# A change to a kernel

A Trainium2 kernel in raw Bass. Each change is traced through the code before it is run; then its result is given, and at the end why.

## The inputs

From the reference program:

~~~python
kernel_name = 'mk_xattn_seq_d1_seqx_r4_0c7efa'
~~~

The reference program's inputs, by name, type and shape:

~~~text
x: float32 [32, 100, 320]
ctx_768: float32 [32, 361, 192]
L0_xattn_n1_g: float32 [320]
L0_xattn_n1_b: float32 [320]
L0_xattn_q1: float32 [320, 320]
L0_xattn_k1: float32 [320, 320]
L0_xattn_v1: float32 [320, 320]
L0_xattn_o1_w: float32 [320, 320]
L0_xattn_o1_b: float32 [320]
L0_xattn_n2_g: float32 [320]
L0_xattn_n2_b: float32 [320]
L0_xattn_q2: float32 [320, 320]
L0_xattn_k2: float32 [192, 320]
L0_xattn_v2: float32 [192, 320]
L0_xattn_o2_w: float32 [320, 320]
L0_xattn_o2_b: float32 [320]
L0_xattn_n3_g: float32 [320]
L0_xattn_n3_b: float32 [320]
L0_xattn_ff_w1: float32 [320, 2560]
L0_xattn_ff_b1: float32 [2560]
L0_xattn_ff_w2: float32 [1280, 320]
L0_xattn_ff_b2: float32 [320]
~~~

## The kernel

This version passes the check below. Parts that the changes do not touch are left out, as marked.

~~~python
from contextlib import ExitStack
import concourse.bass as bass
from concourse import mybir
F32 = mybir.dt.float32
F32R = mybir.dt.float32r
BF16 = mybir.dt.bfloat16
ALU = mybir.AluOpType
ACT = mybir.ActivationFunctionType
AX_X = mybir.AxisListType.X
B, N, D = 32, 100, 320
H, DH = 20, 16
J, C = 361, 192
FF = 1280
EPS = 1e-5
SCALE = DH ** -0.5
P = 128
U = 2
NT = B // U
SL = 6
KS = SL * DH
KM = KS + 3
# ... lines 22 to 29 stand in the diff
HC = H // QH
XB = [(0, 3), (3, HC)]
STEPS = {"first": [(None, 0)], "body": [(0, 1), (1, 0)], "last": [(0, 1), (1, None)]}
NW = 3
# ... lines 34 to 50 stand in the diff
def pv_jobs(x, s):
    return ([] if s is None else [(1, s, g) for g in range(G)]) + ([] if x is None else [(2, x, g) for g in range(G)])
class Plan:
    def __init__(self, name):
        def over(jobs):
            return [job for x, s in STEPS[name] for job in jobs(x, s)]
        self.name = name
        self.work, self.score, self.exp, self.pv = over(work_jobs), over(score_jobs), over(exp_jobs), over(pv_jobs)
        self.work_at = {job: (i % NW, i // NW) for i, job in enumerate(self.work)}
        self.score_at = {job: (i % 2, i // 2) for i, job in enumerate(self.score)}
        self.exp_at = {job: i for i, job in enumerate(self.exp)}
    def on_work(self, k):
        return sum(1 for b, _ in self.work_at.values() if b == k)
    def ahead(self, of_self, u):
        return int(self.name == "body" and of_self and u == 0)
    def pv_before(self, job):
        i = self.exp_at[job] - NPT
        return self.pv.index(self.exp[i][:3]) + 1 if i >= 0 else 0
FIRST, BODY, LAST = Plan("first"), Plan("body"), Plan("last")
class When:
    def __init__(self, plan, t, ahead=0):
# ... lines 72 to 77 stand in the diff
    return [(0, P, 0, w[0:P]), (0, 64, 1, w[P:C]), (64, P, 1, w[P:C])]
def build(nc, x, ctxT, n1_g, n1_b, q1, k1, v1, o1_w, o1_b, n2_g, n2_b, q2, k2, v2, o2_w, o2_b,
          n3_g, n3_b, ff_w1, ff_b1, ff_w2, ff_b2, out):
    x2_dram = nc.dram_tensor("x2_dram", [B * N, D], F32).ap()
    attention_phase(nc, x, ctxT, n1_g, n1_b, (q1, k1, v1), o1_w, o1_b, n2_g, n2_b, q2, k2, v2, o2_w, o2_b,
                    x2_dram.rearrange("(b n) d -> b n d", n=N))
    feed_forward_phase(nc, x2_dram, n3_g, n3_b, ff_w1, ff_b1, ff_w2, ff_b2, out.rearrange("b n d -> (b n) d"))
def attention_phase(nc, x, ctxT, n1_g, n1_b, qkv1, o1_w, o1_b, n2_g, n2_b, q2, k2, v2, o2_w, o2_b, x2_dram):
    with ExitStack() as ctx:
        def sb(name, shape, dt=F32):
            return ctx.enter_context(nc.sbuf_tensor(name, shape, dt))
        names = {"q1": (qkv1[0], 3), "k1": (qkv1[1], 3), "v1": (qkv1[2], 3), "kc": (k2, 2), "vc": (v2, 2),
                 "o1": (o1_w, 3), "q2": (q2, 3), "o2": (o2_w, 3)}
        whi = {k: sb(f"w_{k}_hi", [P, kt, D], F32R) for k, (_, kt) in names.items()}
# ... lines 92 to 135 left out
        xin = two("xin", [N, D])
        x1 = two("x1", [N, D])
# ... lines 138 to 157 left out
        vc = two("vc", [JT[2][1], 3, H, D1])
# ... lines 159 to 168 left out
        score = [ctx.enter_context(nc.psum_tensor(f"score{i}", [P, 512], F32)) for i in range(2)]
# ... lines 170 to 172 left out
        def sem(name, per, first=0):
            s = ctx.enter_context(nc.semaphore(name))
            PER[s], START[s] = per, first
            return s
        def shared(name, count):
            s = sem(name, count(BODY), 1)
            BEFORE[s] = count(FIRST)
# ... lines 180 to 183 left out
        def sem2(name, per, first=0):
            return [sem(f"{name}{u}", per, first) for u in range(U)]
        x_landed, ctx_landed, x2_stored = sem2("x_landed", 16), sem2("ctx_landed", 48), sem2("x2_stored", 16, 16)
        ones_set = sem("ones_set", 0)
        stats_made = sem2("stats_made", 2)
        h_made = sem2("h_made", 2)
        lo_made = sem2("lo_made", 4, 4)
        rest_q_made, rest_k_made, rest_c_made = sem2("rest_q_made", 2, 2), sem2("rest_k_made", 1, 1), sem2("rest_c_made", 3, 3)
        qT_made = sem2("qT_made", 4, 4)
        max_made = sem2("max_made", G + H, G + H)
        mT_made = sem2("mT_made", 4, 4)
        o_normed = sem2("o_normed", 4, 4)
        x1_made, x2_made = sem2("x1_made", 1, 1), sem2("x2_made", 1, 1)
# ... lines 197 to 203 left out
        pv_copied = sem2("pv_copied", 2, 2)
        v_made, vc_made = sem2("v_made", 1, 1), sem2("vc_made", 3, 3)
        kT_made = sem2("kT_made", 2, 2)
        kcT_made = sem2("kcT_made", H // 2, H // 2)
        probs_made = shared("probs_made", lambda plan: len(plan.exp))
        work_ready = [shared(f"work_ready{k}", lambda plan: plan.on_work(k)) for k in range(NW)]
        score_ready = [shared(f"score_ready{k}", lambda plan: len(plan.score) // 2) for k in range(2)]
        exp_ready = [shared(f"exp_ready{k}", lambda plan: len(plan.exp) // 2) for k in range(2)]
        pv_made = shared("pv_made", lambda plan: len(plan.pv))
        dve_step = shared("dve_step", lambda plan: DVE_STEPS[plan.name])
        pool_step = shared("pool_step", lambda plan: POOL_STEPS[plan.name])
        def at(w, s, n):
            if s not in BEFORE:
                return w.t * PER[s] + (w.ahead * PER[s] + START[s] + n)
            if w.plan is FIRST:
                return START[s] + n
            return w.t * PER[s] + (START[s] + BEFORE[s] + n)
        def emptied(w, job, back=0):
            kind, u, i = job
            s, n = {
                "h1": (lo_made[u], 1), "o1t": (lo_made[u], 2), "h2": (lo_made[u], 3), "o2t": (lo_made[u], 4),
                "q1": (rest_q_made[u], 1), "q2": (rest_q_made[u], 2), "k1": (rest_k_made[u], 1),
                "v1": (v_made[u], 1), "kc": (rest_c_made[u], i + 1), "vc": (vc_made[u], i + 1),
                "q1t": (qT_made[u], i + 1), "q2t": (qT_made[u], i + 3), "k1t": (kT_made[u], i + 1),
                "kct": (kcT_made[u], i + 1), "m1t": (mT_made[u], i + 1), "m2t": (mT_made[u], i + 3),
                "o1x": (o_normed[u], i + 1), "o2x": (o_normed[u], i + 3),
                "o1": (x1_made[u], 1), "o2": (x2_made[u], 1),
            }[kind]
            plan = BODY if back else w.plan
            return s, at(When(w.plan, w.t, plan.ahead(kind not in OF_CROSS, u) - back), s, n)
        def wbank(w, job):
            return work[w.plan.work_at[job][0]]
        def wbank16(w, job):
            return wbank(w, job)[:, :].bitcast(BF16)
        def filled(w, job):
            k, n = w.plan.work_at[job]
            return work_ready[k], at(w, work_ready[k], n + 1)
        def q_slots(stack, part):
            return {0: stack[:, :, 0:4:3, :], 1: stack[:, :, 1:5:3, :], 2: stack[:, :, 2, :],
                    "last": stack[:, :, 5, :]}[part]
# ... lines 244 to 251 left out
        def _(sp):
            def load(b, u):
                sp.dma_start(xin[u][:], x[b]).then_inc(x_landed[u], 16)
# ... lines 255 to 263 left out
            with sp.Fori(0, NT - 1) as t:
                now = When(BODY, t)
                for u in range(U):
# ... lines 267 to 269 left out
                    sp.wait_ge(h_made[u], at(now, h_made[u], 1))
                    load(t * U + (U + u), u)
                for u in range(U):
                    sp.wait_ge(x2_made[u], at(now, x2_made[u], 1))
                    sp.dma_start(x2_dram[t * U + u], x2[u][:]).then_inc(x2_stored[u], 16)
            now = When(LAST, NT - 1)
            for u in range(U):
                sp.wait_ge(x2_made[u], at(now, x2_made[u], 1))
# ... lines 278 to 281 left out
        def _(pe):
            filling = [0]
            def fill(w, job):
                assert w.plan.work[filling[0]] == job, (w.plan.work[filling[0]], job)
                filling[0] = (filling[0] + 1) % len(w.plan.work)
                k, n = w.plan.work_at[job]
                if n:
                    pe.wait_ge(*emptied(w, w.plan.work[(n - 1) * NW + k]))
                elif w.plan is not FIRST:
                    pe.wait_ge(*emptied(w, BODY.work[(BODY.on_work(k) - 1) * NW + k], back=1))
            def done(w, ins, job):
                ins.then_inc(work_ready[w.plan.work_at[job][0]], 1)
            def transpose_features(w, job, u):
                fill(w, job)
                for k in range(3):
                    mm = pe.transpose(wbank(w, job)[:, k * N:(k + 1) * N], h[u][:, k * P:(k + 1) * P], identf[0:N, 0:N])
                done(w, mm, job)
            def project(w, job, u, weight, n):
                fill(w, job)
                dst, a, b = wbank(w, job)[0:N, 0:D], t_hi[u], t_lo[u]
                pe.wait_ge(hi_made[u], at(w, hi_made[u], n))
                pe.matmul(dst, a[:, 0, :], whi[weight][:, 0, :], start=True, stop=False)
                pe.matmul(dst, a[:, 0, :], wlo[weight][:, 0, :], start=False, stop=False)
                pe.matmul(dst, a[:, 1, :], whi[weight][:, 1, :], start=False, stop=False)
                pe.matmul(dst, a[:, 1, :], wlo[weight][:, 1, :], start=False, stop=False)
                pe.wait_ge(lo_made[u], at(w, lo_made[u], n))
                pe.matmul(dst, b[:, 0, :], whi[weight][:, 0, :], start=False, stop=False)
                pe.matmul(dst, b[:, 1, :], whi[weight][:, 1, :], start=False, stop=False)
                pe.matmul(dst, a[:, 2, :], whi[weight][:, 2, :], start=False, stop=False)
                done(w, pe.matmul(dst, a[:, 2, :], wlo[weight][:, 2, :], start=False, stop=True), job)
            def project_context(w, u, i):
                pe.wait_ge(ctx_split[u], at(w, ctx_split[u], 1))
                j0, n = JT[i]
                hi0, lo0, last = ctx_hi[:, 0, j0:j0 + n], ctx_lo[:, j0:j0 + n], ctx_hi[:, 1, j0:j0 + n]
                for weight in ("kc", "vc"):
# ... lines 317 to 322 left out
                    pe.matmul(dst, last, whi[weight][:, 1, :], start=False, stop=False)
                    done(w, pe.matmul(dst, last, wlo[weight][:, 1, :], start=False, stop=True), job)
# ... lines 325 to 332 left out
            def transpose_context_stack(w, u, i):
                job = ("kct", u, i)
# ... lines 335 to 340 left out
            def score_bank(w, job):
                n, back, plan = w.plan.score.index(job) - 2, 0, w.plan
                if n < 0:
                    if plan is FIRST:
                        return
                    n, back, plan = n + len(BODY.score), 1, BODY
                a, u, i = plan.score[n]
                before = When(w.plan, w.t, plan.ahead(a == 1, u) - back)
                pe.wait_ge(max_made[u], at(before, max_made[u], (a - 1) * G + i + 1))
            def self_scores(w, u, g):
                k = w.plan.score_at[1, u, g][0]
                score_bank(w, (1, u, g))
                for i in range(HG):
                    hd = g * HG + i
                    mm = pe.matmul(score[k][0:N, i * N:(i + 1) * N], qT[u][0:KS, hd, :], kT[u][0:KS, hd, :],
                                   start=True, stop=True)
                mm.then_inc(score_ready[k], 1)
            def cross_scores(w, u, hd):
                k = w.plan.score_at[2, u, hd][0]
# ... lines 360 to 372 left out
            def scores_for_exp(w, a, u, g, jt):
                e = w.plan.exp_at[a, u, g, jt]
                pe.wait_ge(probs_made, at(w, probs_made, max(e - 1, 0)))
                pe.wait_ge(mT_made[u], at(w, mT_made[u], (a - 1) * 2 + (g * HG + HG - 1) // HB + 1))
                j0, n = JT[jt] if a == 2 else (0, N)
                keys = kcT if a == 2 else kT
                for i in range(HG):
                    hd = g * HG + i
                    mm = pe.matmul(expin[e % 2][0:n, i * N:(i + 1) * N], keys[u][:, hd, j0:j0 + n],
                                   qT[u][:, hd, :], start=True, stop=True)
                mm.then_inc(exp_ready[e % 2], 1)
            def times_v(w, a, u, g):
# ... lines 385 to 390 left out
                pe.wait_ge(probs_made, at(w, probs_made, w.plan.exp_at[a, u, g, tiles[-1]] + 1))
                for some in (range(QH), range(QH, HG)):
                    for jt in tiles:
                        for i in some:
                            hd = g * HG + i
                            n = JT[jt][1] if a == 2 else N
                            v = vc[u][0:n, jt, hd, :] if a == 2 else vs[u][:, hd, :]
                            p0, c0 = 32 * (hd % QH), N * (hd // QH)
                            mm = pe.matmul(attn[p0:p0 + D1, c0:c0 + N], v,
                                           probs[w.plan.exp_at[a, u, g, jt] % NPT][0:n, i * N:(i + 1) * N],
                                           start=(jt == 0), stop=(jt == tiles[-1]))
                mm.then_inc(pv_made, 1)
            def transpose_outputs(w, a, u):
                pe.wait_ge(pv_copied[u], at(w, pv_copied[u], a))
                for i, (c0, c1) in enumerate(XB):
                    job = (f"o{a}x", u, i)
                    fill(w, job)
                    for c in range(c0, c1):
                        mm = pe.transpose(wbank(w, job)[0:N, (c - c0) * P:(c - c0 + 1) * P], pv[u][:, c * N:(c + 1) * N],
                                          identf[:])
                    done(w, mm, job)
            def step(now, x, then, s):
                def cross(first, end):
                    for hd in range(first, end if x is not None else first):
                        cross_scores(now, x, hd)
                def context_stacks(first, end):
# ... lines 417 to 494 stand in the diff
                        pe.wait_ge(pv_copied[s], at(then, pv_copied[s], 1))
# ... lines 496 to 529 stand in the diff
                    pe.wait_ge(stack_q_made[s], at(then, stack_q_made[s], 2))
                    transpose_stack(then, "q2t", s, stack_q[s])
                if x is not None:
                    project(now, ("o2", x, 0), x, "o2", 4)
            start(pe, *work_ready, *score_ready, *exp_ready, pv_made)
            pe.wait_ge(ones_set, 3 * U + 1)
            for m in moments(FIRST, 0):
                step(*m)
            for job in FIRST.work[-NW:]:
                pe.wait_ge(*emptied(When(FIRST, 0), job))
            with pe.Fori(0, NT - 1) as t:
                for m in moments(BODY, t):
                    step(*m)
            for m in moments(LAST, NT - 1):
                step(*m)
        @block.vector
        def _(dve):
# ... lines 547 to 551 left out
            def centre(w, u, a, src):
                link(w, nc.vector.bn_stats(stats[u][:], src[:]))
                nc.vector.memset(spacer[0:1, :], 0.0)
                nc.vector.bn_aggr(mv[u][:], stats[u][:]).then_inc(stats_made[u], 1)
                dve.wait_ge(stats_made[u], at(w, stats_made[u], a))
                link(w, nc.vector.scalar_tensor_tensor(out=centred[u][:], in0=src[:], scalar=mv[u][:, 0:1],
                                                       in1=vec[f"n{a}_g"][:], op0=ALU.subtract, op1=ALU.mult))
            def normalise(w, u, a):
                b = vec[f"n{a}_b"]
                dve.wait_ge(rstd_made[u], at(w, rstd_made[u], a))
                nc.vector.scalar_tensor_tensor(out=h[u][:, D:D + 64], in0=centred[u][:, 2 * P:D], scalar=rstd[u][:],
                                               in1=b[:, 2 * P:D], op0=ALU.mult, op1=ALU.add)
                nc.vector.scalar_tensor_tensor(out=h[u][:, 0:D], in0=centred[u][:], scalar=rstd[u][:],
                                               in1=b[:], op0=ALU.mult, op1=ALU.add).then_inc(h_made[u], 1)
            def lows(w, job, u, n):
                dve.wait_ge(hi_made[u], at(w, hi_made[u], n))
                v = wbank(w, job)[:, 0:3 * N].rearrange("p (k n) -> p k n", k=3)
                nc.vector.tensor_tensor(t_hi[u][64:P, 2, :], v[64:P, 2, :], t_hi[u][64:P, 2, :].bitcast(F32),
                                        ALU.subtract)
                nc.vector.tensor_tensor(t_lo[u][:], v[:, 0:2, :], t_hi[u][:, 0:2, :].bitcast(F32),
                                        ALU.subtract).then_inc(lo_made[u], 1)
            def rest(w, job, n, first, dst, made):
                nc.vector.tensor_tensor(heads(dst[:]), heads(wbank(w, job)[0:n, 0:D]), first,
                                        ALU.subtract).then_inc(made, 1)
            def rest_q_of(w, kind, u, n):
                dve.wait_ge(p0_q_made[u], at(w, p0_q_made[u], n))
                rest(w, (kind, u, 0), N, stack_q[u][:, :, 0, :], rest_q[u], rest_q_made[u])
            def rest_c_of(w, u, i):
                dve.wait_ge(p0_c_made[u], at(w, p0_c_made[u], i + 1))
                rest(w, ("kc", u, i), JT[i][1], stack_c[i][:, :, 0, :], rest_c[i], rest_c_made[u])
            def copy_q(w, kind, u):
                for i in range(2):
                    job = (kind, u, i)
                    dve.wait_ge(*filled(w, job))
                    nc.vector.tensor_copy(qT[u][0:KS, i * HB:(i + 1) * HB, :],
                                          wbank16(w, job)[0:KS, 0:HB * N].rearrange("p (h n) -> p h n", h=HB))\
                        .then_inc(qT_made[u], 1)
# ... lines 589 to 595 left out
            def maxima(w, a, u, i):
                k, n = w.plan.score_at[a, u, i]
                dve.wait_ge(score_ready[k], at(w, score_ready[k], n + 1))
                if a == 1:
                    dst, src = neg_max[u][:, i * HG:(i + 1) * HG], \
                        score[k][0:N, 0:HG * N].rearrange("p (h j) -> p h j", h=HG)
                else:
                    dst, src = neg_max[u][:, i:i + 1], score[k][0:N, 0:J]
                nc.vector.tensor_reduce(dst, src, AX_X, ALU.max, negate=True).then_inc(max_made[u], 1)
            def divide(w, a, u):
                for i, (c0, c1) in enumerate(XB):
                    job = (f"o{a}x", u, i)
                    dve.wait_ge(*filled(w, job))
                    h0, h1 = c0 * QH, c1 * QH
                    o = wbank(w, job)[0:N, 0:(c1 - c0) * P].rearrange("p (h d) -> p h d", d=32)
                    link(w, nc.vector.reciprocal(rden[u][:, h0:h1].unsqueeze(2), o[:, :, DH:D1]))
                    r = rden[u][:, h0:h1].unsqueeze(2).broadcast_to([N, h1 - h0, DH])
                    if h1 == H:
                        nc.vector.tensor_tensor(heads(h[u][:, D:D + 64]), o[:, 16 - h0:, 0:DH], r[:, 16 - h0:, :],
                                                ALU.mult)
                    nc.vector.tensor_tensor(heads(h[u][:, h0 * DH:h1 * DH]), o[:, :, 0:DH], r,
                                            ALU.mult).then_inc(o_normed[u], 1)
            def add_residual(w, a, u, dst, made):
                job = (f"o{a}", u, 0)
                dve.wait_ge(*filled(w, job))
                dve.wait_ge(xres_made[u], at(w, xres_made[u], a))
                nc.vector.tensor_tensor(dst[:], wbank(w, job)[0:N, 0:D], xres[u][:], ALU.add).then_inc(made, 1)
            def step(now, x, then, s):
                def cross_maxima(first, end):
# ... lines 625 to 667 stand in the diff
                if s is not None:
                    divide(then, 1, s)
                    lows(then, ("o1t", s, 0), s, 2)
                    add_residual(then, 1, s, x1[s], x1_made[s])
                    dve.wait_ge(x1_made[s], at(then, x1_made[s], 1))
# ... lines 673 to 682 stand in the diff
                    dve.wait_ge(x2_stored[x], at(now, x2_stored[x], 0))
                    add_residual(now, 2, x, x2[x], x2_made[x])
            start(dve, dve_step, *lo_made, *rest_q_made, *rest_k_made, *rest_c_made, *qT_made, *max_made, *mT_made,
                  *o_normed, *x1_made, *x2_made)
            nc.vector.memset(attn[:, :], 0.0).then_inc(ones_set, 1)
            for u in range(U):
                nc.vector.memset(kT[u][KS:KM, :, :], 1.0).then_inc(ones_set, 1)
# ... lines 690 to 695 stand in the diff
            links[0] = 0
            with dve.Fori(0, NT - 1) as t:
                for m in moments(BODY, t):
                    step(*m)
            assert links[0] == DVE_STEPS["body"], links
            links[0] = 0
            for m in moments(LAST, NT - 1):
                step(*m)
        @block.scalar
        def _(act):
            def high(w, job, u):
                act.wait_ge(*filled(w, job))
                nc.scalar.copy(t_hi[u][:], wbank(w, job)[:, 0:3 * N].rearrange("p (k n) -> p k n", k=3))\
                    .then_inc(hi_made[u], 1)
            def first_q(w, kind, u):
                job = (kind, u, 0)
                act.wait_ge(*filled(w, job))
                src = wbank(w, job)[0:N, 0:D]
                nc.scalar.copy(q_slots(stack_q[u], "last"), heads(src))
                nc.scalar.copy(q_slots(stack_q[u], 0), repeated(src, N, 2)).then_inc(p0_q_made[u], 1)
# ... lines 716 to 721 left out
            def context_parts(w, u, i):
                n = JT[i][1]
                first_k(w, ("kc", u, i), n, stack_c[i], p0_c_made[u])
                copy_v(w, ("vc", u, i), n, vc[u][0:n, i], vc_made[u])
            def exponentials(w, a, u, g, jt):
                e = w.plan.exp_at[a, u, g, jt]
                n = JT[jt][1] if a == 2 else N
                act.wait_ge(exp_ready[e % 2], at(w, exp_ready[e % 2], e // 2 + 1))
                act.wait_ge(pv_made, at(w, pv_made, w.plan.pv_before((a, u, g, jt))))
                nc.scalar.activation(probs[e % NPT][0:n, :], expin[e % 2][0:n, 0:HG * N], ACT.Exp,
                                     scale=SCALE).then_inc(probs_made, 1)
            def copy_product(w, a, u):
                act.wait_ge(pv_made, at(w, pv_made, w.plan.pv.index((a, u, G - 1)) + 1))
                nc.scalar.copy(pv[u][:], attn[:, 0:HC * N]).then_inc(pv_copied[u], 1)
            def copy_k(w, u):
                for i in range(2):
                    job = ("k1t", u, i)
                    act.wait_ge(*filled(w, job))
                    nc.scalar.copy(kT[u][0:KS, i * HB:(i + 1) * HB, :],
                                   wbank16(w, job)[0:KS, 0:HB * N].rearrange("p (h n) -> p h n", h=HB))\
                        .then_inc(kT_made[u], 1)
            def copy_context(w, u, i):
                job = ("kct", u, i)
                act.wait_ge(*filled(w, job))
                nc.scalar.copy(kcT[u][0:KS, 2 * i:2 * i + 2, 0:J],
                               wbank16(w, job)[0:KS, 0:2 * JP].rearrange("p (h j) -> p h j", h=2)[:, :, 0:J])\
                    .then_inc(kcT_made[u], 1)
            def step(now, x, then, s):
                def cross_exponentials(*tiles):
                    for g, jt in tiles if x is not None else ():
                        exponentials(now, 2, x, g, jt)
                def context_copies(first, end):
# ... lines 754 to 791 stand in the diff
                    copy_product(now, 2, x)
                context_copies(9, 10)
                if x is not None:
                    high(now, ("o2t", x, 0), x)
            start(act, probs_made, *pv_copied, *v_made, *vc_made, *kT_made, *kcT_made)
            for m in moments(FIRST, 0):
                step(*m)
            with act.Fori(0, NT - 1) as t:
                for m in moments(BODY, t):
                    step(*m)
            for m in moments(LAST, NT - 1):
                step(*m)
        @block.gpsimd
        def _(pool):
# ... lines 806 to 810 left out
            def inverse_deviation(w, u, a):
                pool.wait_ge(stats_made[u], at(w, stats_made[u], a))
                link(w, nc.gpsimd.tensor_tensor(var_eps[u][:], mv[u][:, 1:2], eps[0:N, :], ALU.add))
                nc.gpsimd.tensor_tensor(rstd[u][:], var_eps[u][:], neg_half[0:N, :], ALU.pow)\
                    .then_inc(rstd_made[u], 1)
            def residual(w, u, a, src):
                nc.gpsimd.tensor_tensor(xres[u][:], src[:], vec[f"o{a}_b"][:], ALU.add).then_inc(xres_made[u], 1)
            def split_context(w, after, u):
                pool.wait_ge(ctx_landed[u], at(after, ctx_landed[u], 48))
                link(w, nc.gpsimd.tensor_tensor(ctx_hi[:], ctx_raw[u][:], one[:].unsqueeze(2).broadcast_to([P, 2, J]),
                                                ALU.mult))
                link(w, nc.gpsimd.tensor_tensor(ctx_hi[64:P, 1, :], ctx_raw[u][64:P, 1, :],
                                                ctx_hi[64:P, 1, :].bitcast(F32), ALU.subtract))
                nc.gpsimd.tensor_tensor(ctx_lo[:], ctx_raw[u][:, 0, :], ctx_hi[:, 0, :].bitcast(F32),
                                        ALU.subtract).then_inc(ctx_split[u], 1)
# ... lines 826 to 831 left out
            def more_parts_q(w, u, n):
                pool.wait_ge(rest_q_made[u], at(w, rest_q_made[u], n))
                more_parts(w, q_slots, stack_q[u], rest_q[u], N, stack_q_made[u])
            def more_parts_c(w, u, i):
                pool.wait_ge(rest_c_made[u], at(w, rest_c_made[u], i + 1))
                more_parts(w, k_slots, stack_c[i], rest_c[i], JT[i][1], stack_c_made[u])
            def split_maxima(w, a, u, i):
                pool.wait_ge(max_made[u], at(w, max_made[u], (i + 1) * 2 if a == 1 else G + (i + 1) * HB))
                c = slice(i * HB, (i + 1) * HB)
                ones = one[0:N, :].broadcast_to([N, HB])
                m, r, parts = neg_max[u][:, c], max_rest[u][:, c], max_parts[u][:, c, :]
                link(w, nc.gpsimd.tensor_tensor(parts[:, :, 0], m, ones, ALU.mult))
                link(w, nc.gpsimd.tensor_tensor(r, m, parts[:, :, 0], ALU.subtract))
                link(w, nc.gpsimd.tensor_tensor(parts[:, :, 1], r, ones, ALU.mult))
# ... lines 846 to 877 stand in the diff
            assert links[0] == POOL_STEPS["first"], links
            links[0] = 0
            with pool.Fori(0, NT - 1) as t:
                for m in moments(BODY, t):
                    step(*m)
            assert links[0] == POOL_STEPS["body"], links
            links[0] = 0
            for m in moments(LAST, NT - 1):
                step(*m)
def make_identity(nc, pool, ident, step):
    nc.gpsimd.memset(ident[:], 0.0).then_inc(step, 1)
    pool.wait_ge(step, 1)
    nc.gpsimd.affine_select(out=ident[:], in_=ident[:], compare_op=ALU.not_equal, fill=1.0, base=0,
# ... lines 891 to 896 left out
def feed_forward_phase(nc, x2, n3_g, n3_b, ff_w1, ff_b1, ff_w2, ff_b2, out):
    with ExitStack() as ctx:
# ... lines 899 to 981 left out
        def sem(name, per, first=0):
            s = ctx.enter_context(nc.semaphore(name))
            PER[s], START[s] = per, first
# ... lines 985 to 988 left out
        def at(t, s, n):
            assert n > 0 or START[s] > 0, s
            return t * PER[s] + (START[s] + n)
# ... lines 992 to 994 left out
        stats_made, h_made, lo_made, hidden_made, y_made = (
# ... lines 996 to 1004 left out
        def _(sp):
# ... lines 1006 to 1013 left out
            with sp.Fori(0, NF - 1) as t:
                for i in range(TT):
                    sp.wait_ge(h_made, at(t, h_made, i + 1))
# ... lines 1017 to 1025 left out
        def _(pe):
            start(pe, turned)
            with pe.Fori(0, NF) as t:
                for i in range(TT):
                    pe.wait_ge(lo_made, at(t, lo_made, max(i - 1, 0)))
                    pe.wait_ge(h_made, at(t, h_made, i + 1))
# ... lines 1032 to 1060 left out
        def _(dve):
# ... lines 1062 to 1074 left out
            with dve.Fori(0, NF) as t:
# ... lines 1076 to 1080 left out
                for i in range(TT):
# ... lines 1082 to 1089 left out
                    nc.vector.scalar_tensor_tensor(out=hb[:, 0:D], in0=centred[i % 2][:], scalar=rstd[i][:],
                                                   in1=vec["b"][:], op0=ALU.mult, op1=ALU.add).then_inc(h_made, 1)
# ... lines 1092 to 1156 left out
_WEIGHTS = ["n1_g", "n1_b", "q1", "k1", "v1", "o1_w", "o1_b", "n2_g", "n2_b", "q2", "k2", "v2", "o2_w", "o2_b",
# ... lines 1158 to 1173 left out
~~~

## The check

Each version is built for the chip and then run in the instruction-level simulator with its race detector on. The run must end, and the outputs must be finite and agree with the reference within bounds. A version can fail by a data race, a semaphore race, a deadlock, NaN or inf, wrong values, a read of memory that it has not written, or a refusal by the build. The simulator fills memory that was never written with NaN and refuses most reads of bytes that still belong to an earlier tile. The race detector takes semaphore waits and drains, with what follows from them, as order. Queue order serves between TensorE's matmuls and transposes, except in the row-tile case below; on another engine it does not order a compute instruction's write after an earlier compute instruction's read, whatever the distance. It also counts as data races, when nothing orders them, two engines on one PSUM bank and 32-partition quadrant, reads included; two matmuls from different row tiles of one tiling mode into one bank and quadrant; and two Pool instructions in which different Q7 cores both read or both write the same 16 partitions, the cores being counted from each operand's start partition. A wait on an engine's compute instruction covers its earlier compute instructions. Most reads of SBUF or PSUM bytes last written under another tensor's name are refused, padding included.

## Change 1, to the kernel above

~~~diff
--- before.py
+++ after.py
@@ -22,8 +22,8 @@
 JT = [(0, 120), (120, 120), (240, 121)]
 JP = 362
 G, HG = 4, 5
-DVE_STEPS = {"first": 6, "body": 16, "last": 10}
-POOL_STEPS = {"first": 18, "body": 44, "last": 26}
+DVE_STEPS = {"first": 8, "body": 16, "last": 8}
+POOL_STEPS = {"first": 19, "body": 44, "last": 25}
 HB = 10
 D1 = DH + 1
 QH = 4
@@ -34,17 +34,17 @@
 NPT = 6
 OF_CROSS = ("m2t", "o2x", "o2t", "o2")
 def work_jobs(x, s):
-    order = [("kc", 0), ("vc", 0), ("h1", 0), ("kc", 1), ("vc", 1), ("q1", 0), ("k1", 0), ("v1", 0),
-             ("kc", 2), ("vc", 2), ("q1t", 0), ("q1t", 1), ("k1t", 0), ("k1t", 1), ("kct", 0), ("kct", 1),
-             ("m1t", 0), ("m1t", 1), ("m2t", 0), ("m2t", 1), ("kct", 2), ("kct", 3), ("o1x", 0), ("o1x", 1),
-             ("kct", 4), ("o1t", 0), ("kct", 5), ("o1", 0), ("kct", 6), ("h2", 0), ("kct", 7), ("q2", 0),
-             ("kct", 8), ("o2x", 0), ("o2x", 1), ("kct", 9), ("o2t", 0), ("q2t", 0), ("q2t", 1), ("o2", 0)]
+    order = [("h1", 0), ("q1", 0), ("k1", 0), ("v1", 0), ("kc", 0), ("vc", 0), ("kc", 1), ("vc", 1),
+             ("q1t", 0), ("q1t", 1), ("k1t", 0), ("k1t", 1), ("kc", 2), ("vc", 2), ("m1t", 0), ("m1t", 1),
+             ("m2t", 0), ("m2t", 1), ("kct", 0), ("o1x", 0), ("o1x", 1), ("kct", 1), ("o1t", 0), ("kct", 2), ("o1", 0),
+             ("kct", 3), ("kct", 4), ("kct", 5), ("h2", 0), ("kct", 6), ("q2", 0), ("kct", 7), ("kct", 8), ("kct", 9),
+             ("o2x", 0), ("o2x", 1), ("o2t", 0), ("q2t", 0), ("q2t", 1), ("o2", 0)]
     whose = {kind: x if kind in OF_CROSS else s for kind, _ in order}
     return [(kind, whose[kind], i) for kind, i in order if whose[kind] is not None]
 def score_jobs(x, s):
     cross = [] if x is None else [(2, x, hd) for hd in range(H)]
     own = [] if s is None else [(1, s, g) for g in range(G)]
-    return cross[:16] + own[:2] + cross[16:17] + own[2:] + cross[17:]
+    return cross + own
 def exp_jobs(x, s):
     return ([] if s is None else [(1, s, g, 0) for g in range(G)]) + \
         ([] if x is None else [(2, x, g, j) for g in range(G) for j in range(3)])
@@ -72,6 +72,8 @@
         self.plan, self.t, self.ahead = plan, t, ahead
 def moments(plan, t):
     return [(When(plan, t), x, When(plan, t, plan.ahead(True, s)), s) for x, s in STEPS[plan.name]]
+def coming(now, x, s):
+    return (now, 1 - s) if x is None else (When(BODY, now.t, 1), x)
 def rows3(w):
     return [(0, P, 0, w[0:P]), (0, P, 1, w[P:2 * P]), (0, 64, 2, w[2 * P:D]), (64, P, 2, w[2 * P:D])]
 def rows2(w):
@@ -417,78 +419,70 @@
                     for i in range(first, end if s is not None else first):
                         pe.wait_ge(stack_c_made[s], at(then, stack_c_made[s], 3))
                         transpose_context_stack(then, s, i)
+                if s is not None:
+                    pe.wait_ge(h_made[s], at(then, h_made[s], 1))
+                    transpose_features(then, ("h1", s, 0), s)
                 if x is not None:
                     pe.wait_ge(qT_made[x], at(now, qT_made[x], 4))
                 cross(0, 2)
                 if s is not None:
+                    project(then, ("q1", s, 0), s, "q1", 1)
+                cross(2, 4)
+                if s is not None:
+                    project(then, ("k1", s, 0), s, "k1", 1)
+                cross(4, 6)
+                if s is not None:
+                    project(then, ("v1", s, 0), s, "v1", 1)
+                cross(6, 8)
+                if s is not None:
                     project_context(then, s, 0)
-                cross(2, 4)
-                if s is not None:
-                    pe.wait_ge(h_made[s], at(then, h_made[s], 1))
-                    transpose_features(then, ("h1", s, 0), s)
-                cross(4, 5)
+                cross(8, 11)
                 if s is not None:
                     project_context(then, s, 1)
-                cross(5, 6)
-                if s is not None:
-                    project(then, ("q1", s, 0), s, "q1", 1)
-                cross(6, 8)
-                if s is not None:
-                    project(then, ("k1", s, 0), s, "k1", 1)
-                cross(8, 9)
-                if s is not None:
-                    project(then, ("v1", s, 0), s, "v1", 1)
-                cross(9, 11)
-                if s is not None:
-                    project_context(then, s, 2)
                 cross(11, 13)
                 if s is not None:
                     pe.wait_ge(stack_q_made[s], at(then, stack_q_made[s], 1))
                     transpose_stack(then, "q1t", s, stack_q[s])
-                cross(13, 15)
+                cross(13, 16)
                 if s is not None:
                     pe.wait_ge(stack_k_made[s], at(then, stack_k_made[s], 1))
                     transpose_stack(then, "k1t", s, stack_k[s])
-                cross(15, 16)
-                if s is not None:
-                    pe.wait_ge(qT_made[s], at(then, qT_made[s], 2))
-                    pe.wait_ge(kT_made[s], at(then, kT_made[s], 2))
-                    self_scores(then, s, 0)
-                    self_scores(then, s, 1)
-                cross(16, 17)
-                if s is not None:
-                    self_scores(then, s, 2)
-                    self_scores(then, s, 3)
-                cross(17, 20)
-                context_stacks(0, 2)
-                if s is not None:
-                    pe.wait_ge(pv_copied[s], at(then, pv_copied[s], 0))
+                cross(16, 20)
+                if s is not None:
+                    for g in range(G):
+                        pe.wait_ge(qT_made[s], at(then, qT_made[s], g // 2 + 1))
+                        pe.wait_ge(kT_made[s], at(then, kT_made[s], g // 2 + 1))
+                        self_scores(then, s, g)
+                    project_context(then, s, 2)
                     transpose_max(then, 1, s)
                     scores_for_exp(then, 1, s, 0, 0)
                     scores_for_exp(then, 1, s, 1, 0)
+                    pe.wait_ge(pv_copied[s], at(then, pv_copied[s], 0))
                     times_v(then, 1, s, 0)
                     scores_for_exp(then, 1, s, 2, 0)
                     times_v(then, 1, s, 1)
                     scores_for_exp(then, 1, s, 3, 0)
                     times_v(then, 1, s, 2)
+                    times_v(then, 1, s, 3)
                 if x is not None:
                     transpose_max(now, 2, x)
                     scores_for_exp(now, 2, x, 0, 0)
-                if s is not None:
-                    times_v(then, 1, s, 3)
-                if x is not None:
                     scores_for_exp(now, 2, x, 0, 1)
+                context_stacks(0, 1)
+                if s is not None:
+                    transpose_outputs(then, 1, s)
+                if x is not None:
                     scores_for_exp(now, 2, x, 0, 2)
-                context_stacks(2, 4)
-                if s is not None:
-                    transpose_outputs(then, 1, s)
-                if x is not None:
                     scores_for_exp(now, 2, x, 1, 0)
-                    scores_for_exp(now, 2, x, 1, 1)
-                context_stacks(4, 5)
+                context_stacks(1, 2)
                 if s is not None:
                     pe.wait_ge(o_normed[s], at(then, o_normed[s], 2))
                     transpose_features(then, ("o1t", s, 0), s)
+                if x is not None:
+                    scores_for_exp(now, 2, x, 1, 1)
+                context_stacks(2, 3)
+                if s is not None:
+                    project(then, ("o1", s, 0), s, "o1", 2)
                 if x is not None:
                     scores_for_exp(now, 2, x, 1, 2)
                     if s is not None:
@@ -496,34 +490,33 @@
                     else:
                         pe.wait_ge(pv_copied[1 - x], at(now, pv_copied[1 - x], 2))
                     times_v(now, 2, x, 0)
-                context_stacks(5, 6)
-                if s is not None:
-                    project(then, ("o1", s, 0), s, "o1", 2)
+                context_stacks(3, 4)
                 if x is not None:
                     scores_for_exp(now, 2, x, 2, 0)
                     scores_for_exp(now, 2, x, 2, 1)
-                context_stacks(6, 7)
+                context_stacks(4, 6)
+                if s is not None:
+                    pe.wait_ge(h_made[s], at(then, h_made[s], 2))
+                    transpose_features(then, ("h2", s, 0), s)
                 if x is not None:
                     scores_for_exp(now, 2, x, 2, 2)
                     times_v(now, 2, x, 1)
-                if s is not None:
-                    pe.wait_ge(h_made[s], at(then, h_made[s], 2))
-                    transpose_features(then, ("h2", s, 0), s)
+                context_stacks(6, 7)
+                if s is not None:
+                    project(then, ("q2", s, 0), s, "q2", 3)
                 if x is not None:
                     scores_for_exp(now, 2, x, 3, 0)
                     scores_for_exp(now, 2, x, 3, 1)
+                    times_v(now, 2, x, 2)
                 context_stacks(7, 8)
-                if s is not None:
-                    project(then, ("q2", s, 0), s, "q2", 3)
                 if x is not None:
                     scores_for_exp(now, 2, x, 3, 2)
-                    times_v(now, 2, x, 2)
+                context_stacks(8, 9)
+                if x is not None:
                     times_v(now, 2, x, 3)
-                context_stacks(8, 9)
+                context_stacks(9, 10)
                 if x is not None:
                     transpose_outputs(now, 2, x)
-                context_stacks(9, 10)
-                if x is not None:
                     pe.wait_ge(o_normed[x], at(now, o_normed[x], 4))
                     transpose_features(now, ("o2t", x, 0), x)
                 if s is not None:
@@ -625,43 +618,28 @@
                     for hd in range(first, end if x is not None else first):
                         maxima(now, 2, x, hd)
                 if s is not None:
-                    dve.wait_ge(x_landed[s], at(then, x_landed[s], 16))
-                    centre(then, s, 1, xin[s])
-                cross_maxima(0, 2)
-                if s is not None:
-                    normalise(then, s, 1)
-                cross_maxima(2, 3)
-                if s is not None:
-                    rest_c_of(then, s, 0)
+                    lows(then, ("h1", s, 0), s, 1)
+                cross_maxima(0, 3)
+                if s is not None:
+                    rest_q_of(then, "q1", s, 1)
                 cross_maxima(3, 5)
-                if s is not None:
-                    lows(then, ("h1", s, 0), s, 1)
-                cross_maxima(5, 6)
-                if s is not None:
-                    rest_c_of(then, s, 1)
-                cross_maxima(6, 7)
-                if s is not None:
-                    rest_q_of(then, "q1", s, 1)
-                cross_maxima(7, 9)
                 if s is not None:
                     dve.wait_ge(p0_k_made[s], at(then, p0_k_made[s], 1))
                     rest(then, ("k1", s, 0), N, stack_k[s][:, :, 0, :], rest_k[s], rest_k_made[s])
-                cross_maxima(9, 11)
-                if s is not None:
+                cross_maxima(5, 9)
+                if s is not None:
+                    rest_c_of(then, s, 0)
+                cross_maxima(9, 12)
+                if s is not None:
+                    rest_c_of(then, s, 1)
+                cross_maxima(12, 13)
+                if s is not None:
+                    copy_q(then, "q1t", s)
+                cross_maxima(13, 20)
+                if s is not None:
+                    for g in range(G):
+                        maxima(then, 1, s, g)
                     rest_c_of(then, s, 2)
-                cross_maxima(11, 13)
-                if s is not None:
-                    copy_q(then, "q1t", s)
-                cross_maxima(13, 16)
-                if s is not None:
-                    maxima(then, 1, s, 0)
-                    maxima(then, 1, s, 1)
-                cross_maxima(16, 17)
-                if s is not None:
-                    maxima(then, 1, s, 2)
-                    maxima(then, 1, s, 3)
-                cross_maxima(17, 20)
-                if s is not None:
                     copy_max(then, 1, s)
                 if x is not None:
                     copy_max(now, 2, x)
@@ -673,10 +651,17 @@
                     centre(then, s, 2, x1[s])
                     normalise(then, s, 2)
                     lows(then, ("h2", s, 0), s, 3)
+                if now.plan is not LAST:
+                    after, u = coming(now, x, s)
+                    dve.wait_ge(x_landed[u], at(after, x_landed[u], 16))
+                    centre(after, u, 1, xin[u])
+                if s is not None:
                     rest_q_of(then, "q2", s, 2)
                 if x is not None:
                     divide(now, 2, x)
                     lows(now, ("o2t", x, 0), x, 4)
+                if now.plan is not LAST:
+                    normalise(after, u, 1)
                 if s is not None:
                     copy_q(then, "q2t", s)
                 if x is not None:
@@ -690,6 +675,10 @@
                 nc.vector.memset(kcT[u][KS:KM, :, :], 1.0).then_inc(ones_set, 1)
                 nc.vector.memset(vs[u][:, :, DH:D1], 1.0)
                 nc.vector.memset(vc[u][:, :, :, DH:D1], 1.0).then_inc(ones_set, 1)
+            now = When(FIRST, 0)
+            dve.wait_ge(x_landed[0], at(now, x_landed[0], 16))
+            centre(now, 0, 1, xin[0])
+            normalise(now, 0, 1)
             for m in moments(FIRST, 0):
                 step(*m)
             assert links[0] == DVE_STEPS["first"], links
@@ -754,38 +743,37 @@
                     for i in range(first, end if s is not None else first):
                         copy_context(then, s, i)
                 if s is not None:
-                    context_parts(then, s, 0)
                     high(then, ("h1", s, 0), s)
-                    context_parts(then, s, 1)
                     first_q(then, "q1", s)
                     first_k(then, ("k1", s, 0), N, stack_k[s], p0_k_made[s])
                     copy_v(then, ("v1", s, 0), N, vs[s], v_made[s])
+                    context_parts(then, s, 0)
+                    context_parts(then, s, 1)
+                    copy_k(then, s)
                     context_parts(then, s, 2)
-                    copy_k(then, s)
-                context_copies(0, 2)
-                if s is not None:
                     for g in range(G):
                         exponentials(then, 1, s, g, 0)
-                cross_exponentials((0, 0))
-                if s is not None:
                     copy_product(then, 1, s)
-                cross_exponentials((0, 1), (0, 2))
-                context_copies(2, 4)
-                cross_exponentials((1, 0), (1, 1))
-                context_copies(4, 5)
+                cross_exponentials((0, 0), (0, 1))
+                context_copies(0, 1)
+                cross_exponentials((0, 2), (1, 0))
+                context_copies(1, 2)
                 if s is not None:
                     high(then, ("o1t", s, 0), s)
+                cross_exponentials((1, 1))
+                context_copies(2, 3)
                 cross_exponentials((1, 2))
-                context_copies(5, 6)
+                context_copies(3, 4)
                 cross_exponentials((2, 0), (2, 1))
+                context_copies(4, 6)
+                if s is not None:
+                    high(then, ("h2", s, 0), s)
+                cross_exponentials((2, 2))
                 context_copies(6, 7)
-                cross_exponentials((2, 2))
-                if s is not None:
-                    high(then, ("h2", s, 0), s)
+                if s is not None:
+                    first_q(then, "q2", s)
                 cross_exponentials((3, 0), (3, 1))
                 context_copies(7, 8)
-                if s is not None:
-                    first_q(then, "q2", s)
                 cross_exponentials((3, 2))
                 context_copies(8, 9)
                 if x is not None:
@@ -846,32 +834,35 @@
                 nc.gpsimd.tensor_tensor(parts[:, :, 2], r, parts[:, :, 1], ALU.subtract).then_inc(parts_made[u], 1)
             def step(now, x, then, s):
                 if s is not None:
-                    inverse_deviation(then, s, 1)
-                    pool.wait_ge(x_landed[s], at(then, x_landed[s], 16))
-                    residual(then, s, 1, xin[s])
-                    more_parts_c(then, s, 0)
                     more_parts_q(then, s, 1)
                     pool.wait_ge(rest_k_made[s], at(then, rest_k_made[s], 1))
                     more_parts(then, k_slots, stack_k[s], rest_k[s], N, stack_k_made[s])
+                    more_parts_c(then, s, 0)
                     more_parts_c(then, s, 1)
+                    pool.wait_ge(x2_made[s], at(then, x2_made[s], 0))
+                    residual(then, s, 1, xin[s])
                 if x is not None:
                     split_maxima(now, 2, x, 0)
                 if s is not None:
-                    more_parts_c(then, s, 2)
                     for i in range(2):
                         split_maxima(then, 1, s, i)
                 if x is not None:
                     split_maxima(now, 2, x, 1)
+                if s is not None:
+                    more_parts_c(then, s, 2)
+                    inverse_deviation(then, s, 2)
+                    residual(then, s, 2, x1[s])
+                if now.plan is not LAST:
+                    after, u = coming(now, x, s)
+                    inverse_deviation(after, u, 1)
+                if s is not None:
+                    more_parts_q(then, s, 2)
                 if now.plan is not LAST:
                     pool.wait_ge(*filled(then, ("vc", s, 2)))
-                    after = When(BODY, now.t, 1) if x is not None else now
-                    split_context(now, after, 1 - s)
-                if s is not None:
-                    inverse_deviation(then, s, 2)
-                    residual(then, s, 2, x1[s])
-                    more_parts_q(then, s, 2)
+                    split_context(now, after, u)
             start(pool, pool_step)
             now = When(FIRST, 0)
+            inverse_deviation(now, 0, 1)
             split_context(now, now, 0)
             for m in moments(FIRST, 0):
                 step(*m)
~~~

### Trace

1. Hunks in order.
- The constants `DVE_STEPS` and `POOL_STEPS` change.
- `work_jobs` gets a new order over the three work banks. `score_jobs` becomes cross then own.
- `coming` is new.
- The PE step moves h1 to the front, kc/vc 2 behind the self scores, kct 0 to 7 later, and `pv_copied[s]` 0 to just before `times_v`.
- The DVE step drops norm 1 of `s`. It does norm 1 of the coming batch in stats, mv, centred and h, with a prologue for u=0.
- The ACT step is reordered to match.
- On Pool, `inverse_deviation(...,1)` moves one step ahead. Residual 1 waits on `x2_made` instead of `x_landed`, and `more_parts_c` 2 and `split_context` move.

2. Link counts. DVE: `centre` has 2 links and `divide` has 2.
- FIRST: prologue 2, divide 2, centre 2, coming 2, so 8.
- BODY: two steps of 8, so 16.
- LAST: 2+2+2 in the first step and 2 in the second, so 8.

Pool: the old totals fit with 1 for `more_parts`, 3 for `split_maxima`, 2 for a context split and 1 for a deviation (old FIRST 18).
- New FIRST: 1+2, then 6+6+1+1+2, so 19.
- BODY: 2·(6+12+2+2) = 44.
- LAST: 6+12+1+6 = 25.

All agree with the constants.

3. Does `coming` name the right batch?
- FIRST (None,0) gives u=1 at FIRST t=0. The next step uses s=1 at BODY t=0, the same `at` value for per-batch semaphores.
- Body (0,1) gives u=0 with ahead 1, and the next step is s=0 with ahead 1.
- Body (1,0) gives u=1 with ahead 1, which is the next trip. From t=14 it serves LAST t=15.
- LAST makes none, and its second step has s=None.

The shared `dve_step` and `pool_step` ignore `ahead` in `at`, so links keep their count.

4. `h[x]` has two users in one step. `divide(now, 2, x)` writes it, PE turns it as o2t, then `normalise(after, u, 1)` with u=x overwrites it. Can the overwrite pass the PE read? `lows(now, ("o2t", x, 0), x, 4)` comes between. It waits for `hi_made`, which ACT raises after `filled` of o2t, so the transposes have completed.

The other scratch:
- `centred[x]` and `stats[x]` were last read in the previous step, and the rstd wait and link and `stats_made` waits cover those reads.
- `mv[x]` was read by Pool before `rstd_made`, which DVE waited for.
- `rstd[x]` is rewritten only after a `stats_made` that follows the DVE's last read.

5. `xres[s]`: residual 1 overwrites what `add_residual(now, 2, ...)` read one step before. The new wait is `at(then, x2_made[s], 0)`.
- s=1, trip t: t+1, which is the start value plus t stores.
- s=0, trip t: t+2, which includes the x=0 residual of the same trip.
- FIRST: 1, set by `start`.

Is the dropped Pool wait on `x_landed` missed? `more_parts_q` waits on `rest_q_made`, and DVE raised that after its own `x_landed` wait, so the load is ordered.

The printed `xin` reload waits on `h_made` n=1. Lines 267–269 are left out, so whether a wait on Pool's `xin` read stands there is unseen. The old code also needed one, since its residual 1 came after `inverse_deviation` and was not covered by `h_made`.

6. Can SP and DVE block each other? Body t step one wants x[2t+2]. SP loads it at the start of trip t after `h_made[0]` for t, raised a step earlier. Step two wants x[2t+3], loaded after `h_made[1]` for t, also raised earlier. SP's `x2_made` waits of trip t-1 are met at that trip's end. No printed wait closes a cycle. The `x_landed` targets are 16t+16+16, one load each.

7. PE fill order against `work_jobs`: h1, q1, k1, v1, kc0/vc0, kc1/vc1, q1t, k1t, kc2/vc2, m1t, m2t, kct0, o1x, kct1, o1t, kct2, o1, kct3, kct4, kct5, h2, kct6, q2, kct7, kct8, kct9, o2x, o2t, q2t, o2. This matches, 40 per step, 80 per body. FIRST has 34.

8. Deadlock in the first half of a step. Within a trip, a fill needs the job three back emptied, and a score needs the maximum two back.
- Cross 5 needs max 3, behind `rest_q`; q1 is already filled.
- Cross 7 needs max 5, behind rest k1; k1 is filled.
- vc1 needs kc0 emptied, behind max 8; cross 8 is issued.
- q1t1 needs kc1 emptied, behind max 11; cross 11 is issued.
- Cross 15 needs max 13, behind `copy_q`; q1t is filled.
- vc2 needs k1t0, and ACT runs `copy_k` before `context_parts` 2.
- m1t1 needs kc2, and `rest_c_of` 2 precedes `copy_max`.
- m2t0 needs vc2, copied before ACT's exponentials.

None turns back on itself.

9. The second half, with self e=0..3 and cross e=4..15.
- ACT's kct0 follows e5, and PE issues e4 and e5 first.
- o1 (24) needs kct1 (21), which follows e7; e7 is issued.
- kct4 needs kct2, after e8. h2 needs kct3, after e9. kct6 needs kct4, after e11.
- kct8 needs kct6, after e12. o2x0 needs kct7, after e14.
- kct9 needs `rest_q` 2, behind the coming `centre`, which needs only `x_landed` and its own stats.

The ring of six probs: e10 needs product 5, issued before it. e13 needs product 6, issued after e12. e16..e19 need at most product 8 of the previous step. No cycle.

10. Does the normalise just before `copy_q` of q2t stall? It waits on Pool's `inverse_deviation(after, u, 1)`, which follows residual 2 and precedes `more_parts_q` 2 and the `vc` wait. Its `stats_made` was already raised, so it runs.

11. Score banks with the new order. BODY job 0 refers back to index 46, (1,0,2), ahead 1 minus 1. At t=0 it waits `max_made[0]` ≥ 24+3, met by FIRST's g=2 in bank 0. A step has 24 jobs, so parity holds. Self scores wait for half `g // 2 + 1`; g=0,1 are heads 0–9 and g=2,3 are heads 10–19, equal to HB=10.

12. Shared `stack_c`, `rest_c` and `ctx_hi`. The next `first_k` waits for kc of the next step, and the Trainium skill states that matmuls complete in program order, so all kct reads have ended. `split_context` still waits for vc 2, now the last reader. `attn` is protected by `pv_copied[s]` 0 before the first `times_v`; the earlier exp scores touch only `expin`.

13. First reads. PE's first job is now h1 in place of a context projection. Its `h_made` wait follows `rstd_made` from Pool, so it still covers earlier Pool work such as the identity. `eps`, `neg_half` and the vectors are set in lines left out. Pool's old first operation also read `one` with no printed wait other than `ctx_landed`, so setup seems to lie before the block.

14. Weighing. No printed line leads to a fault. The riskiest new access is norm 1's early write into `h[x]`, closed by `lows` waiting for `hi_made` 4. What remains is the unseen SP waits and the setup of `eps`. The forecast is that this version should pass.

Verdict before the run: it passes the check (chance of passing: 88 in 100).

### Result

The version passed the check.

## Why change 1 passed

A near version failed with a data race:

~~~text
RaceCondition: Single-core race (core 0)
READ(xres0) without proper synchronization with prior op WRITE(xres0) which is Pool instruction #81, but this READ is only synchronized with Pool instructions through #77.
Prior Instruction I-4577 :  PL TensorTensor out=[dt.float32@xres0_set:[[320, 100], [1, 320]]] in=[dt.float32@xin0_set:[[320, 100], [1, 320]], dt.float32@o1_b_rows_set:[[320, 100], [1, 320]]] op=AluOpType.add  update:S[xres_made0]++1
[cut]
~~~

From that version to this one:

~~~diff
--- before.py
+++ after.py
@@ -835,5 +835,4 @@
             def step(now, x, then, s):
                 if s is not None:
-                    residual(then, s, 1, xin[s])
                     more_parts_q(then, s, 1)
                     pool.wait_ge(rest_k_made[s], at(then, rest_k_made[s], 1))
@@ -841,4 +840,6 @@
                     more_parts_c(then, s, 0)
                     more_parts_c(then, s, 1)
+                    pool.wait_ge(x2_made[s], at(then, x2_made[s], 0))
+                    residual(then, s, 1, xin[s])
                 if x is not None:
                     split_maxima(now, 2, x, 0)
~~~

The easiest place to break was `xres[s]`. Each `u` has one such buffer. Pool's `residual(then, s, 1, xin[s])` refills it one step after DVE's `add_residual(now, 2, x, x2[x], x2_made[x])` reads it.

In the old kernel Pool first ran `inverse_deviation(then, s, 1)`, whose `stats_made` wait could be met only by `centre(then, s, 1, xin[s])`. DVE ran that after the previous step's `add_residual`. The change moves both a step earlier, ahead of that `add_residual`, so `stats_made` no longer covers the read.

The near version refilled first thing in the step. Its message names the write of `xres0` from `xin0` and `o1_b_rows`, which is residual 1, and a read ordered only through Pool #77 while the write is #81. The reader is likely the second `add_residual` of batch 0.

Here `pool.wait_ge(x2_made[s], at(then, x2_made[s], 0))` stands before the refill. With one increment per batch and a start of 1 it asks t+1 for s=1 and t+2 for s=0, which is met only once that read has finished (at t=0 for s=1, and in FIRST, the start value meets it and there is no earlier read). The move alone also gives the order: `more_parts_q(then, s, 1)` now stands before the refill and waits on `rest_q_made[s]`, which DVE raises in this step, after the previous step's `add_residual`, and a wait on an engine's compute instruction covers its earlier compute instructions. The deciding rule comes from the check and the message: a write after another engine's read needs a wait that covers the read.

On a chip. No chip run of this version is shown, and a pass in the simulator leaves that open.

The trace in hindsight. The forecast was right. Step 5 decided it: it named the refill of `xres[s]` against the earlier `add_residual` and counted t+1 and t+2, both correct. Step 14 ranked `h[x]` as riskier, but the near version's run failed on `xres0`. Step 6 is false where it says `h_made[0]` for t was "raised a step earlier": it was raised by `normalise(after, u, 1)` in step one of trip t-1, two steps before step one of trip t (for t=0, by the prologue's `normalise(now, 0, 1)`). Its conclusion stands. Step 5's doubt about the `xin` reload rested on left-out SP lines, and step 13's "setup seems to lie before the block" was a guess; the pass settles both for the simulator.

To carry over. When a statistic or normalisation is moved a step earlier, list the buffer reuses that its semaphore wait had also been ordering on other engines, and check that each refill still waits for the last reader of the previous use.
